# Placement of the two per-layer value/output weight-product steps in the hand-ordered trip of a fused Mamba plus local-attention kernel

A Trainium2 kernel in Tile, reviewed for correctness before it was run.

## The reference

~~~python
import numpy as np
import jax
import jax.numpy as jnp
def _softmax(x, axis=-1):
    return jax.nn.softmax(x, axis=axis)
def _gelu(x):
    return jax.nn.gelu(x, approximate=True)
def _silu(x):
    return jax.nn.silu(x)
def _sigmoid(x):
    return jax.nn.sigmoid(x)
def _layernorm(x, axis=-1, eps=1e-05):
    m = jnp.mean(x, axis=axis, keepdims=True)
    v = jnp.var(x, axis=axis, keepdims=True)
    return (x - m) / jnp.sqrt(v + eps)
def _scatter_add(tgt, idx, src, axis=0):
    return tgt.at[idx].add(src)
def _segment_sum(src, seg, n):
    return jax.ops.segment_sum(src, seg, n)
kernel_name = 'mk_recurrent_d1_jaxref_r8_fcbeb9'
def setup_inputs(seed: int=0):
    np.random.seed(seed)
    _w = jnp.asarray
    def _L0_attn_setup():
        import jax, jax.numpy as jnp
        import numpy as np
        import math
        D_MODEL = 128
        D_INNER = 256
        D_HALF = D_INNER // 2
        D_STATE = 16
        D_CONV = 4
        DT_RANK = 64
        B_SZ = 4
        L = 256
        def _dw_conv(x, w, b):
            y = jax.lax.conv_general_dilated(x, w, window_strides=(1,), padding='SAME', feature_group_count=x.shape[-1], dimension_numbers=('NWC', 'WIO', 'NWC'))
            return y + b
        def _selective_scan(u, delta, A, Bc, Cc, D):
            b, l, d = u.shape
            n = A.shape[1]
            def step(h, inp):
                d_t, u_t, B_t, C_t = inp
                dA = jnp.exp(d_t[..., None] * A)
                h = dA * h + (d_t * u_t)[..., None] * B_t[:, None, :]
                y = jnp.einsum('bdn,bn->bd', h, C_t)
                return (h, y)
            h0 = jnp.zeros((b, d, n), u.dtype)
            xs = (jnp.moveaxis(delta, 1, 0), jnp.moveaxis(u, 1, 0), jnp.moveaxis(Bc, 1, 0), jnp.moveaxis(Cc, 1, 0))
            _, ys = jax.lax.scan(step, h0, xs)
            return jnp.moveaxis(ys, 0, 1) + u * D
        key = jax.random.key(seed)
        ks = jax.random.split(key, 12)
        x = jax.random.normal(ks[0], (B_SZ, L, D_MODEL), jnp.float32)
        W_in = jax.random.normal(ks[1], (D_MODEL, D_INNER), jnp.float32) * D_MODEL ** (-0.5)
        conv_x_w = jax.random.normal(ks[2], (D_CONV, 1, D_HALF), jnp.float32) * D_CONV ** (-0.5)
        conv_x_b = jnp.zeros((D_HALF,), jnp.float32)
        conv_z_w = jax.random.normal(ks[3], (D_CONV, 1, D_HALF), jnp.float32) * D_CONV ** (-0.5)
        conv_z_b = jnp.zeros((D_HALF,), jnp.float32)
        W_xdbl = jax.random.normal(ks[4], (D_HALF, DT_RANK + 2 * D_STATE), jnp.float32) * D_HALF ** (-0.5)
        dt_init_std = DT_RANK ** (-0.5)
        W_dt = jax.random.uniform(ks[5], (DT_RANK, D_HALF), jnp.float32, -dt_init_std, dt_init_std)
        rand_vals = jax.random.uniform(ks[6], (D_HALF,))
        dt_bias = jnp.exp(rand_vals * (math.log(0.1) - math.log(0.001)) + math.log(0.001))
        dt_bias = jnp.clip(dt_bias, 0.0001)
        inv_dt = dt_bias + jnp.log(-jnp.expm1(-dt_bias))
        D = jnp.ones((D_HALF,), jnp.float32)
        W_out = jax.random.normal(ks[7], (D_INNER, D_MODEL), jnp.float32) * D_INNER ** (-0.5)
        b_out = jnp.zeros((D_MODEL,), jnp.float32)
        return dict(x=x, W_in=W_in, conv_x_w=conv_x_w, conv_x_b=conv_x_b, conv_z_w=conv_z_w, conv_z_b=conv_z_b, W_xdbl=W_xdbl, W_dt=W_dt, inv_dt=inv_dt, D=D, W_out=W_out, b_out=b_out)
    _L0_attn_in = _L0_attn_setup()
    def _L0_ffn_setup():
        import jax, jax.numpy as jnp
        import numpy as np
        DIM = 128
        DEPTH = 6
        HEADS = 16
        DIM_HEAD = 64
        WINDOW = 32
        INNER = HEADS * DIM_HEAD
        DIM_INNER = int(DIM * 4 * 2 / 3)
        QK_SCALE = 8.0
        def shift_tokens(t):
            a, s = jnp.split(t, 2, -1)
            s = jnp.pad(s, ((0, 0), (1, 0), (0, 0)))[:, :-1]
            return jnp.concatenate([a, s], -1)
        def l2norm(t):
            return t / jnp.maximum(jnp.linalg.norm(t, axis=-1, keepdims=True), 1e-12)
        def rotate_half(x):
            x1, x2 = jnp.split(x, 2, -1)
            return jnp.concatenate([-x2, x1], -1)
        def rotary_tables(n):
            half = jnp.arange(0, DIM_HEAD, 2, dtype=jnp.float32)
            inv_freq = 1.0 / 10000.0 ** (half / DIM_HEAD)
            t = jnp.arange(n, dtype=jnp.float32)
            freqs = t[:, None] * inv_freq[None, :]
            freqs = jnp.concatenate([freqs, freqs], -1)
            base_scale = (half + 0.4 * DIM_HEAD) / (1.4 * DIM_HEAD)
            power = (t - n // 2) / (WINDOW // 2)
            scale = base_scale[None, :] ** power[:, None]
            scale = jnp.concatenate([scale, scale], -1)
            return (freqs, scale)
        def local_attention(q, k, v):
            b, h, n, d = q.shape
            w = WINDOW
            nw = n // w
            bq = q.reshape(b, h, nw, w, d)
            bk = k.reshape(b, h, nw, w, d)
            bv = v.reshape(b, h, nw, w, d)
            def look(t):
                p = jnp.pad(t, ((0, 0), (0, 0), (1, 0), (0, 0), (0, 0)))
                return jnp.concatenate([p[:, :, :nw], p[:, :, 1:]], axis=3)
            bk2, bv2 = (look(bk), look(bv))
            seq = jnp.arange(n).reshape(nw, w)
            seq_p = jnp.pad(seq, ((1, 0), (0, 0)), constant_values=-1)
            jt = jnp.concatenate([seq_p[:nw], seq_p[1:]], axis=1)
            it = seq[:, :, None]
            jb = jt[:, None, :]
            mask = (it < jb) | (it > jb + w) | (jb == -1)
            sim = jnp.einsum('bhwie,bhwje->bhwij', bq, bk2) * QK_SCALE
            sim = jnp.where(mask, -jnp.finfo(sim.dtype).max, sim)
            attn = jax.nn.softmax(sim, -1)
            out = jnp.einsum('bhwij,bhwje->bhwie', attn, bv2)
            return out.reshape(b, h, n, d)
        def attn_layer(x, Wqkv, qs, ksc, Wo):
            b, n, _ = x.shape
            qkv = x @ Wqkv
            q, k, v = jnp.split(qkv, 3, -1)
            sh = lambda t: t.reshape(b, n, HEADS, DIM_HEAD).transpose(0, 2, 1, 3)
            q, k, v = (sh(q), sh(k), sh(v))
            q = l2norm(q) * qs
            k = l2norm(k) * ksc
            freqs, scale = rotary_tables(n)
            cos, sin = (jnp.cos(freqs), jnp.sin(freqs))
            q = q * cos * scale + rotate_half(q) * sin * scale
            inv = 1.0 / scale
            k = k * cos * inv + rotate_half(k) * sin * inv
            out = local_attention(q, k, v)
            out = out.transpose(0, 2, 1, 3).reshape(b, n, INNER)
            return out @ Wo
        def ffn_layer(x, g, bln, W1, b1, W2, b2):
            mu = x.mean(-1, keepdims=True)
            var = ((x - mu) ** 2).mean(-1, keepdims=True)
            xn = (x - mu) / jnp.sqrt(var + 1e-05) * g + bln
            hg = xn @ W1 + b1
            a, gate = jnp.split(hg, 2, -1)
            return a * jax.nn.gelu(gate, approximate=False) @ W2 + b2
        key = jax.random.key(seed)
        ks = jax.random.split(key, 8)
        B, N = (2, 256)
        init = lambda k, shape: jax.random.normal(k, shape, jnp.float32) * 0.02
        return {'x': jax.random.normal(ks[0], (B, N, DIM), jnp.float32), 'Wqkv': init(ks[1], (DEPTH, DIM, 3 * INNER)), 'q_scale': jnp.ones((DEPTH, DIM_HEAD), jnp.float32), 'k_scale': jnp.ones((DEPTH, DIM_HEAD), jnp.float32), 'Wo': init(ks[2], (DEPTH, INNER, DIM)), 'ln_g': jnp.ones((DEPTH, DIM), jnp.float32), 'ln_b': jnp.zeros((DEPTH, DIM), jnp.float32), 'W1': init(ks[3], (DEPTH, DIM, 2 * DIM_INNER)), 'b1': jnp.zeros((DEPTH, 2 * DIM_INNER), jnp.float32), 'W2': init(ks[4], (DEPTH, DIM_INNER, DIM)), 'b2': jnp.zeros((DEPTH, DIM), jnp.float32)}
    _L0_ffn_in = _L0_ffn_setup()
    _d = {'L0_attn_x': _L0_attn_in['x'], 'L0_attn_W_in': _L0_attn_in['W_in'], 'L0_attn_conv_x_w': _L0_attn_in['conv_x_w'], 'L0_attn_conv_x_b': _L0_attn_in['conv_x_b'], 'L0_attn_conv_z_w': _L0_attn_in['conv_z_w'], 'L0_attn_conv_z_b': _L0_attn_in['conv_z_b'], 'L0_attn_W_xdbl': _L0_attn_in['W_xdbl'], 'L0_attn_W_dt': _L0_attn_in['W_dt'], 'L0_attn_inv_dt': _L0_attn_in['inv_dt'], 'L0_attn_D': _L0_attn_in['D'], 'L0_attn_W_out': _L0_attn_in['W_out'], 'L0_attn_b_out': _L0_attn_in['b_out'], 'L0_ffn_Wqkv': _L0_ffn_in['Wqkv'], 'L0_ffn_q_scale': _L0_ffn_in['q_scale'], 'L0_ffn_k_scale': _L0_ffn_in['k_scale'], 'L0_ffn_Wo': _L0_ffn_in['Wo'], 'L0_ffn_ln_g': _L0_ffn_in['ln_g'], 'L0_ffn_ln_b': _L0_ffn_in['ln_b'], 'L0_ffn_W1': _L0_ffn_in['W1'], 'L0_ffn_b1': _L0_ffn_in['b1'], 'L0_ffn_W2': _L0_ffn_in['W2'], 'L0_ffn_b2': _L0_ffn_in['b2']}
    _x0 = _d['L0_attn_x']
    _d['L0_attn_x'] = jax.random.normal(jax.random.fold_in(jax.random.key(seed), 1), (16, 256, 128), dtype=_x0.dtype)
    del _x0
    return _d
def reference(L0_attn_x, L0_attn_W_in, L0_attn_conv_x_w, L0_attn_conv_x_b, L0_attn_conv_z_w, L0_attn_conv_z_b, L0_attn_W_xdbl, L0_attn_W_dt, L0_attn_inv_dt, L0_attn_D, L0_attn_W_out, L0_attn_b_out, L0_ffn_Wqkv, L0_ffn_q_scale, L0_ffn_k_scale, L0_ffn_Wo, L0_ffn_ln_g, L0_ffn_ln_b, L0_ffn_W1, L0_ffn_b1, L0_ffn_W2, L0_ffn_b2):
    def _L0_attn_ref(x, W_in, conv_x_w, conv_x_b, conv_z_w, conv_z_b, W_xdbl, W_dt, inv_dt, D, W_out, b_out):
        import jax, jax.numpy as jnp
        import numpy as np
        import math
        D_MODEL = 128
        D_INNER = 256
        D_HALF = D_INNER // 2
        D_STATE = 16
        D_CONV = 4
        DT_RANK = 64
        B_SZ = 4
        L = 256
        def _dw_conv(x, w, b):
            y = jax.lax.conv_general_dilated(x, w, window_strides=(1,), padding='SAME', feature_group_count=x.shape[-1], dimension_numbers=('NWC', 'WIO', 'NWC'))
            return y + b
        def _selective_scan(u, delta, A, Bc, Cc, D):
            b, l, d = u.shape
            n = A.shape[1]
            def step(h, inp):
                d_t, u_t, B_t, C_t = inp
                dA = jnp.exp(d_t[..., None] * A)
                h = dA * h + (d_t * u_t)[..., None] * B_t[:, None, :]
                y = jnp.einsum('bdn,bn->bd', h, C_t)
                return (h, y)
            h0 = jnp.zeros((b, d, n), u.dtype)
            xs = (jnp.moveaxis(delta, 1, 0), jnp.moveaxis(u, 1, 0), jnp.moveaxis(Bc, 1, 0), jnp.moveaxis(Cc, 1, 0))
            _, ys = jax.lax.scan(step, h0, xs)
            return jnp.moveaxis(ys, 0, 1) + u * D
        xz = x @ W_in
        xs, z = jnp.split(xz, 2, axis=-1)
        A = -jnp.tile(jnp.arange(1, D_STATE + 1, dtype=jnp.float32), (D_HALF, 1))
        xs = jax.nn.silu(_dw_conv(xs, conv_x_w, conv_x_b))
        z = jax.nn.silu(_dw_conv(z, conv_z_w, conv_z_b))
        x_dbl = xs @ W_xdbl
        dt_low, Bc, Cc = jnp.split(x_dbl, [DT_RANK, DT_RANK + D_STATE], axis=-1)
        dt = dt_low @ W_dt + inv_dt
        delta = jax.nn.softplus(dt + inv_dt)
        y = _selective_scan(xs, delta, A, Bc, Cc, D)
        y = jnp.concatenate([y, z], axis=-1)
        return y @ W_out + b_out
    def _L0_ffn_ref(x, Wqkv, q_scale, k_scale, Wo, ln_g, ln_b, W1, b1, W2, b2):
        import jax, jax.numpy as jnp
        import numpy as np
        DIM = 128
        DEPTH = 6
        HEADS = 16
        DIM_HEAD = 64
        WINDOW = 32
        INNER = HEADS * DIM_HEAD
        DIM_INNER = int(DIM * 4 * 2 / 3)
        QK_SCALE = 8.0
        def shift_tokens(t):
            a, s = jnp.split(t, 2, -1)
            s = jnp.pad(s, ((0, 0), (1, 0), (0, 0)))[:, :-1]
            return jnp.concatenate([a, s], -1)
        def l2norm(t):
            return t / jnp.maximum(jnp.linalg.norm(t, axis=-1, keepdims=True), 1e-12)
        def rotate_half(x):
            x1, x2 = jnp.split(x, 2, -1)
            return jnp.concatenate([-x2, x1], -1)
        def rotary_tables(n):
            half = jnp.arange(0, DIM_HEAD, 2, dtype=jnp.float32)
            inv_freq = 1.0 / 10000.0 ** (half / DIM_HEAD)
            t = jnp.arange(n, dtype=jnp.float32)
            freqs = t[:, None] * inv_freq[None, :]
            freqs = jnp.concatenate([freqs, freqs], -1)
            base_scale = (half + 0.4 * DIM_HEAD) / (1.4 * DIM_HEAD)
            power = (t - n // 2) / (WINDOW // 2)
            scale = base_scale[None, :] ** power[:, None]
            scale = jnp.concatenate([scale, scale], -1)
            return (freqs, scale)
        def local_attention(q, k, v):
            b, h, n, d = q.shape
            w = WINDOW
            nw = n // w
            bq = q.reshape(b, h, nw, w, d)
            bk = k.reshape(b, h, nw, w, d)
            bv = v.reshape(b, h, nw, w, d)
            def look(t):
                p = jnp.pad(t, ((0, 0), (0, 0), (1, 0), (0, 0), (0, 0)))
                return jnp.concatenate([p[:, :, :nw], p[:, :, 1:]], axis=3)
            bk2, bv2 = (look(bk), look(bv))
            seq = jnp.arange(n).reshape(nw, w)
            seq_p = jnp.pad(seq, ((1, 0), (0, 0)), constant_values=-1)
            jt = jnp.concatenate([seq_p[:nw], seq_p[1:]], axis=1)
            it = seq[:, :, None]
            jb = jt[:, None, :]
            mask = (it < jb) | (it > jb + w) | (jb == -1)
            sim = jnp.einsum('bhwie,bhwje->bhwij', bq, bk2) * QK_SCALE
            sim = jnp.where(mask, -jnp.finfo(sim.dtype).max, sim)
            attn = jax.nn.softmax(sim, -1)
            out = jnp.einsum('bhwij,bhwje->bhwie', attn, bv2)
            return out.reshape(b, h, n, d)
        def attn_layer(x, Wqkv, qs, ksc, Wo):
            b, n, _ = x.shape
            qkv = x @ Wqkv
            q, k, v = jnp.split(qkv, 3, -1)
            sh = lambda t: t.reshape(b, n, HEADS, DIM_HEAD).transpose(0, 2, 1, 3)
            q, k, v = (sh(q), sh(k), sh(v))
            q = l2norm(q) * qs
            k = l2norm(k) * ksc
            freqs, scale = rotary_tables(n)
            cos, sin = (jnp.cos(freqs), jnp.sin(freqs))
            q = q * cos * scale + rotate_half(q) * sin * scale
            inv = 1.0 / scale
            k = k * cos * inv + rotate_half(k) * sin * inv
            out = local_attention(q, k, v)
            out = out.transpose(0, 2, 1, 3).reshape(b, n, INNER)
            return out @ Wo
        def ffn_layer(x, g, bln, W1, b1, W2, b2):
            mu = x.mean(-1, keepdims=True)
            var = ((x - mu) ** 2).mean(-1, keepdims=True)
            xn = (x - mu) / jnp.sqrt(var + 1e-05) * g + bln
            hg = xn @ W1 + b1
            a, gate = jnp.split(hg, 2, -1)
            return a * jax.nn.gelu(gate, approximate=False) @ W2 + b2
        for i in range(DEPTH):
            x = attn_layer(shift_tokens(x), Wqkv[i], q_scale[i], k_scale[i], Wo[i]) + x
            x = ffn_layer(shift_tokens(x), ln_g[i], ln_b[i], W1[i], b1[i], W2[i], b2[i]) + x
        return x
    x = L0_attn_x
    xn = _layernorm(x, axis=-1)
    s = _L0_attn_ref(xn, L0_attn_W_in, L0_attn_conv_x_w, L0_attn_conv_x_b, L0_attn_conv_z_w, L0_attn_conv_z_b, L0_attn_W_xdbl, L0_attn_W_dt, L0_attn_inv_dt, L0_attn_D, L0_attn_W_out, L0_attn_b_out)
    g = _silu(_L0_ffn_ref(xn, L0_ffn_Wqkv, L0_ffn_q_scale, L0_ffn_k_scale, L0_ffn_Wo, L0_ffn_ln_g, L0_ffn_ln_b, L0_ffn_W1, L0_ffn_b1, L0_ffn_W2, L0_ffn_b2))
    x = x + s * g
    return x
_drawn_inputs = setup_inputs
def setup_inputs(seed=0):
    import zlib
    import numpy as np
    out = dict(_drawn_inputs(seed))
    spreads = {'L0_attn_conv_x_b': (0.0, 0.325),
     'L0_attn_conv_z_b': (0.0, 2.0),
     'L0_attn_D': (1.0, 0.6),
     'L0_attn_b_out': (0.0, 2.0),
     'L0_ffn_q_scale': (1.0, 0.6),
     'L0_ffn_k_scale': (1.0, 0.6),
     'L0_ffn_ln_g': (1.0, 0.6),
     'L0_ffn_ln_b': (0.0, 0.8),
     'L0_ffn_b1': (0.0, 0.8),
     'L0_ffn_b2': (0.0, 0.1)}
    factors = {'L0_attn_W_xdbl': 5.262,
     'L0_attn_W_dt': 8.0,
     'L0_attn_inv_dt': 7.51,
     'L0_ffn_W1': 5.052,
     'L0_ffn_W2': 4.97,
     'L0_attn_conv_z_w': 8.0}
    for name, (base, spread) in spreads.items():
        noise = np.random.default_rng([zlib.crc32(name.encode()), seed]).standard_normal(out[name].shape)
        drawn = base * np.exp(spread * noise) if base else spread * noise
        out[name] = jnp.asarray(drawn.astype(out[name].dtype))
    for name, factor in factors.items():
        out[name] = (out[name] * factor).astype(out[name].dtype)
    return out
~~~

## The kernel before

This version deadlocked:

~~~text
DeadlockException: Deadlock detected!
Tile pm_608 (needed by I-609, InstMatmult from kernel.py::372) is waiting for a slot of tag 'a' of pool 'pst' (bufs=1); all of that tag's slots are held by pz_599.
If the tiles on a line above must be live at the same time, raise bufs= for their tag or give some of them another tag.
  line 775, in kernel: with tile.TileContext(nc) as tc:
~~~

~~~python
from contextlib import ExitStack
import concourse.bass as bass
import concourse.tile as tile
from concourse import mybir
from concourse._compat import with_exitstack
from concourse.masks import make_identity
FP = mybir.dt.float32
BF = mybir.dt.bfloat16
I32 = mybir.dt.int32
AF = mybir.ActivationFunctionType
ALU = mybir.AluOpType
AX = mybir.AxisListType
B, L, DM = 16, 256, 128
NT = B * L
DEPTH = 6
H, DH, W = 16, 64, 32
NP = H // 2
DI = 341
CH = [(0, 128), (128, 128), (256, DI - 256)]
NS, DTR = 16, 64
G = 512
NG = NT // G
NB = L // 128
@with_exitstack
def tile_kernel(ctx: ExitStack, tc: tile.TileContext, a, out):
    nc = tc.nc
    PSUM = bass.MemoryType.PSUM
    const = ctx.enter_context(tc.tile_pool(name="const", bufs=1))
    wts = ctx.enter_context(tc.tile_pool(name="wts", bufs=1))
    p = ctx.enter_context(tc.tile_pool(name="at", bufs=1))
    ff = ctx.enter_context(tc.tile_pool(name="ff", bufs=1))
    mb = ctx.enter_context(tc.tile_pool(name="mb", bufs=1))
    far = ctx.enter_context(tc.tile_pool(name="far", bufs=2, space=bass.MemoryType.DRAM))
    pst = ctx.enter_context(tc.tile_pool(name="pst", bufs=1, space=PSUM))
    psz = ctx.enter_context(tc.tile_pool(name="psz", bufs=2, space=PSUM))
    where = dict(m="a", z1="a", z2="c", q="b", k="b", v="c", qT="c", kT="a", s="c", w="b", av="a", o="a", h="cab")
    def pair(name, which):
        return pst.tile([128, 1024], FP, name=name, tag=which)
    def bank(name):
        return psz.tile([128, G], FP, name=name, tag="z")
    xflat = const.tile([128, W + B * (L + 1)], FP, name="xT")
    xT = xflat[:, W:].rearrange("p (b t) -> p b t", b=B)
    nc.gpsimd.memset(xflat[:, 0:W], 0.0)
    nc.gpsimd.memset(xT[64:128, :, 0:1], 0.0)
    halves = ((slice(0, 64), 0), (slice(64, 128), 1))
    x_rows = a["x"].rearrange("(n p) d -> p n d", p=128)
    out_rows = out.rearrange("(n p) d -> p n d", p=128)
    ident = const.tile([128, 128], FP, name="ident")
    make_identity(nc, ident)
    mhalf = const.tile([128, 4], FP, name="mhalf")
    nc.gpsimd.memset(mhalf, -0.5)
    wqk_of, wvo_of, mix_of, ffw_of, qks_of, tab_of = {}, {}, {}, {}, {}, {}
    def load_wqk(layer, i):
        w = wts.tile([128, H * DH], FP, name="wqk", bufs=4)
        nc.sync.dma_start(out=w, in_=a["Wqk"][layer, :, i * 1024 : (i + 1) * 1024])
        wqk_of[layer, i] = w
    def load_qks(layer):
        qks = wts.tile([128, 4 * DH], FP, name="qks")
        nc.sync.dma_start(out=qks, in_=a["qks"][layer].partition_broadcast(128))
        qks_of[layer] = qks
    def load_first(g):
        xt = ff.tile([128, 4, DM], FP, name="first", bufs=2)
        nc.sync.dma_start(out=xt, in_=x_rows[:, 4 * g : 4 * g + 4, :])
        return xt
    first_rows = [load_first(0)]
    load_wqk(0, 0)
    load_qks(0)
    load_wqk(0, 1)
    first_rows.append(load_first(1))
    rot = const.tile([128, NB, 4, DH], FP, name="rot")
    nc.scalar.dma_start(out=rot, in_=a["rot"])
    mask_f = ff.tile([128, 3, 64], FP, name="mask_f", tag="gl", bufs=2)
    nc.scalar.dma_start(out=mask_f, in_=a["mask"])
    mp = const.tile([128, 5], FP, name="mp")
    w_in = ff.tile([128, 2 * DM], FP, name="w_in", tag="gl", bufs=2)
    taps = p.tile([128, 4, 2 * DM], FP, name="taps", tag="at", bufs=2)
    w_xd = const.tile([128, DTR + 2 * NS], FP, name="w_xd")
    w_dt = const.tile([DTR, DM], FP, name="w_dt")
    w_out = const.tile([128, 2, DM], FP, name="w_out")
    lnp = const.tile([128, 2, DEPTH], FP, name="lnp")
    b1 = const.tile([128, DEPTH, 6], FP, name="b1")
    b2 = const.tile([128, DEPTH], FP, name="b2")
    for to, what in (
        (taps, a["taps"].partition_broadcast(128)),
        (w_in, a["W_in"]),
        (mp, a["mp"]),
        (w_xd, a["W_xdbl"]),
        (w_dt, a["W_dt"]),
        (w_out, a["W_out"].rearrange("(c p) m -> p c m", p=128)),
        (lnp, a["ln"]),
        (b1, a["b1"]),
        (b2, a["b2"]),
    ):
        nc.sync.dma_start(out=to, in_=what)
    mask = const.tile([128, 3, 64], BF, name="mask")
    ident_h = const.tile([128, 128], BF, name="ident_h")
    w_conv = const.tile([128, 4, 2 * DM], FP, name="w_conv")
    twice = const.tile([128, 1], FP, name="twice")
    def make_constants():
        nc.vector.tensor_tensor(twice, mp[:, 2:3], mp[:, 2:3], ALU.add)
        nc.vector.tensor_copy(ident_h, ident)
        nc.vector.tensor_copy(mask, mask_f)
        nc.vector.tensor_tensor(
            w_conv, taps, w_in.unsqueeze(1).to_broadcast([128, 4, 2 * DM]), ALU.mult
        )
    def load_wvo(layer):
        two = []
        for name in ("WvT", "Wo"):
            w = wts.tile([128, NP, DM], FP, name=name)
            nc.sync.dma_start(out=w, in_=a[name][layer].rearrange("(c p) m -> p c m", p=128))
            two.append(w)
        wvo_of[layer] = two
    def load_ffn_weights(layer):
        w1 = wts.tile([128, 2 * DI], FP, name="w1")
        nc.sync.dma_start(out=w1, in_=a["W1"][layer])
        w2 = wts.tile([128, 3, DM], FP, name="w2")
        for c, (c0, n) in enumerate(CH):
            nc.sync.dma_start(out=w2[0:n, c, :], in_=a["W2"][layer, c0 : c0 + n, :])
        ffw_of[layer] = w1, w2
    def make_tab(layer):
        tab = wts.tile([128, NB, 4 * DH], FP, name="tab", bufs=2)
        nc.vector.tensor_tensor(
            tab,
            rot.rearrange("p n f d -> p n (f d)"),
            qks_of[layer].unsqueeze(1).to_broadcast([128, NB, 4 * DH]),
            ALU.mult,
        )
        tab_of[layer] = tab
    def bn_rows(pool, mv, xt, which):
        for i in which:
            st = pool.tile([128, 6], FP, name="st", bufs=2)
            nc.vector.bn_stats(st, xt[:, i, :])
            nc.vector.bn_aggr(mv[:, i, :], st)
    def row_rstd(pool, mv):
        rstd = pool.tile([128, 4], FP, name="rstd", bufs=2)
        nc.gpsimd.tensor_scalar(rstd, mv[:, :, 1], 1e-5, None, ALU.add)
        nc.gpsimd.tensor_tensor(rstd, rstd, mhalf, ALU.pow)
        return rstd
    def row_stats(pool, xt):
        mv = pool.tile([128, 4, 2], FP, name="mv", bufs=2)
        bn_rows(pool, mv, xt, range(4))
        return mv, row_rstd(pool, mv)
    def normed(to, xt, mv, rstd):
        for i in range(4):
            nc.vector.tensor_scalar(
                to[:, i, :], xt[:, i, :], mv[:, i, 0:1], rstd[:, i : i + 1],
                ALU.subtract, ALU.mult,
            )
    def turned(xt, name):
        pt = bank(name)
        for i in range(4):
            nc.tensor.transpose(pt[:, i * 128 : (i + 1) * 128], xt[:, i, :], ident)
        return pt
    xn_of = {}
    def first_norm(g):
        if len(first_rows) <= g:
            first_rows.append(load_first(g))
        xt = first_rows[g]
        yield
        stats = row_stats(ff, xt)
        yield
        normed(xt, xt, *stats)
        yield
        pt = turned(xt, "pt1")
        xn_of[g] = far.tile([128, G], FP, name="xn", bufs=NG)
        for hh, o in halves:
            at = xT[hh, 2 * g : 2 * g + 2, o : o + L]
            nc.scalar.copy(at, pt[hh].rearrange("p (s t) -> p s t", s=2))
            nc.sync.dma_start(out=xn_of[g][hh].rearrange("p (s t) -> p s t", s=2), in_=at)
        yield
    pads = [const.tile([128, 2, L + 3], FP, name=f"pad{i}") for i in range(2)]
    for t in pads:
        nc.gpsimd.memset(t[:, :, 0:1], 0.0)
        nc.gpsimd.memset(t[:, :, L + 1 : L + 3], 0.0)
    s_of = {}
    def before_scan(g, to):
        pad = pads[g % 2]
        nc.sync.dma_start(
            out=pad[:, :, 1 : L + 1], in_=xn_of[g].rearrange("p (s t) -> p s t", s=2)
        )
        yield
        cvs = []
        for half in range(2):
            pz = bank("pz")
            for k in range(4):
                nc.tensor.matmul(
                    pz.rearrange("p (s t) -> p s t", s=2),
                    w_conv[:, k, half * 128 : (half + 1) * 128],
                    pad[:, :, k : k + L],
                    start=(k == 0),
                    stop=(k == 3),
                )
            cv = mb.tile([128, G], FP, name=f"cv{half}")
            nc.scalar.activation(cv, pz, AF.Identity, bias=mp[:, half : half + 1])
            cvs.append(cv)
            yield
        for cv in cvs:
            nc.scalar.activation(cv, cv, AF.Silu)
        u, z = cvs
        to["z"] = far.tile([128, G], FP, name="z")
        nc.sync.dma_start(out=to["z"], in_=z)
        yield
        pl = bank("pl")
        nc.tensor.matmul(pl[0 : DTR + 2 * NS], w_xd, u, start=True, stop=True)
        low = mb.tile([DTR + 2 * NS, G], FP, name="low", tag="w")
        nc.scalar.copy(low, pl[0 : DTR + 2 * NS])
        rows = to["rows"] = far.tile([2, NS, G], FP, name="rows")
        nc.sync.dma_start(
            out=rows.rearrange("r n t -> (r n) t"), in_=low[DTR : DTR + 2 * NS]
        )
        yield
        pd = bank("pd")
        nc.tensor.matmul(pd, w_dt, low[0:DTR], start=True, stop=True)
        delta = mb.tile([128, G], FP, name="v", bufs=2)
        nc.scalar.activation(delta, pd, AF.Softplus, bias=twice)
        yield
        du = mb.tile([128, G], FP, name="du", bufs=2)
        nc.vector.tensor_tensor(du, delta, u, ALU.mult)
        nc.gpsimd.memset(delta[:, L : L + 1], 1e30)
        y = mb.tile([128, G], FP, name="y", bufs=2)
        nc.vector.tensor_scalar_mul(y, u, mp[:, 3:4])
        to.update(delta=delta, du=du, y=y)
        yield
    of, bc, dA, hs = {}, {}, {}, {}
    now = [None, None]
    def bring():
        g, n = now
        if n + 2 < NS:
            bc[n + 2] = mb.tile([128, 2, G], FP, name="bc", bufs=3)
            nc.sync.dma_start(
                out=bc[n + 2], in_=of[g]["rows"][:, n + 2, :].partition_broadcast(128)
            )
        if n == NS - 1:
            of[g]["zt"] = mb.tile([128, G], FP, name="z", tag="w")
            nc.sync.dma_start(out=of[g]["zt"], in_=of[g]["z"])
    def weigh():
        g, n = now
        if 0 < n <= NS:
            y = of[g]["y"]
            nc.gpsimd.tensor_tensor(hs[n - 1], bc[n - 1][:, 1, :], hs[n - 1], ALU.mult)
            nc.gpsimd.tensor_tensor(y, y, hs[n - 1], ALU.add)
    def advance():
        g, n = now
        if 0 <= n < NS:
            hs[n] = mb.tile([128, G], FP, name="hs", bufs=2)
            nc.vector.tensor_tensor_scan(
                hs[n], dA[n], bc[n][:, 0, :], 0.0, ALU.mult, ALU.add
            )
    def decay():
        g, n = now
        if 0 <= n + 1 < NS:
            dA[n + 1] = mb.tile([128, G], FP, name="dA", bufs=2)
            nc.scalar.activation(dA[n + 1], of[g]["delta"], AF.Exp, scale=-float(n + 2))
    def drive():
        g, n = now
        if 0 <= n + 1 < NS:
            nc.gpsimd.tensor_tensor(
                bc[n + 1][:, 0, :], bc[n + 1][:, 0, :], of[g]["du"], ALU.mult
            )
    def put_out():
        g, n = now
        if n == NS + 1:
            y = of[g]["y"]
            po = bank("po")
            nc.tensor.matmul(po, w_out[:, 0, :], y, start=True, stop=False)
            nc.tensor.matmul(po, w_out[:, 1, :], of[g]["zt"], start=False, stop=True)
            nc.scalar.activation(y, po, AF.Identity, bias=mp[:, 4:5])
            s_of[g] = far.tile([128, G], FP, name="s", bufs=NG)
            nc.sync.dma_start(out=s_of[g], in_=y)
    def feed_forward(layer, g):
        if g == 0:
            load_ffn_weights(layer)
        w1, w2 = ffw_of[layer]
        yield
        yield
        pt = bank("pt1")
        for i in range(4):
            c0 = (i % NB) * 128
            nc.tensor.transpose(
                pt[:, i * 128 : (i + 1) * 128], xT[:, 2 * g + i // NB, c0 : c0 + 128], ident
            )
        pt = pt.rearrange("p (n d) -> p n d", n=4)
        stats = row_stats(ff, pt)
        yield
        xt = ff.tile([128, 4, DM], FP, name="xt")
        normed(xt, pt, *stats)
        yield
        yield
        pt = turned(xt, "pt1")
        xn = ff.tile([128, G], FP, name="xn")
        nc.scalar.activation(
            xn, pt, AF.Identity,
            bias=lnp[:, 1, layer : layer + 1], scale=lnp[:, 0, layer : layer + 1],
        )
        yield
        yield
        yield
        u = ff.tile([128, 3, G], FP, name="u")
        for c, (c0, n) in enumerate(CH):
            ph = pair("ph", where["h"][c])
            for i in range(2):
                nc.tensor.matmul(
                    ph[0:n, i * G : (i + 1) * G],
                    w1[:, i * DI + c0 : i * DI + c0 + n],
                    xn,
                    start=True,
                    stop=True,
                )
            gl = ff.tile([128, G], FP, name="gl", bufs=2)
            nc.scalar.activation(
                gl[0:n], ph[0:n, G : 2 * G], AF.Gelu, bias=b1[0:n, layer, 3 + c : 4 + c]
            )
            nc.vector.scalar_tensor_tensor(
                u[0:n, c, :],
                ph[0:n, 0:G],
                b1[0:n, layer, c : c + 1],
                gl[0:n],
                ALU.add,
                ALU.mult,
            )
        yield
        yield
        po = bank("po")
        for c, (c0, n) in enumerate(CH):
            nc.tensor.matmul(po, w2[0:n, c, :], u[0:n, c, :], start=(c == 0), stop=(c == 2))
        for hh, o in halves:
            res = xT[hh, 2 * g : 2 * g + 2, o : o + L]
            nc.vector.scalar_tensor_tensor(
                res,
                po[hh].rearrange("p (s t) -> p s t", s=2),
                b2[hh, layer : layer + 1],
                res,
                ALU.add,
                ALU.add,
            )
        if layer == DEPTH - 1:
            ending.append(g)
        yield
    def end(g):
        xr = ff.tile([128, 4, DM], FP, name="xr", tag="xt")
        nc.sync.dma_start(out=xr, in_=x_rows[:, 4 * g : 4 * g + 4, :])
        sT = ff.tile([128, G], FP, name="sT", tag="gl", bufs=2)
        nc.sync.dma_start(out=sT, in_=s_of[g])
        sg = ff.tile([128, 2, L], FP, name="xn")
        for hh, o in halves:
            nc.scalar.activation(sg[hh], xT[hh, 2 * g : 2 * g + 2, o : o + L], AF.Silu)
        sg = sg.rearrange("p s t -> p (s t)")
        nc.vector.tensor_tensor(sg, sg, sT, ALU.mult)
        pt = bank("pt1")
        for i in range(4):
            cc = slice(i * 128, (i + 1) * 128)
            nc.tensor.transpose(pt[:, cc], sg[:, cc], ident)
        nc.vector.tensor_tensor(xr, pt.rearrange("p (n d) -> p n d", n=4), xr, ALU.add)
        nc.sync.dma_start(out=out_rows[:, 4 * g : 4 * g + 4, :], in_=xr)
    BL = B * NB
    blocks = [dict(layer=n // BL, s=n % BL // NB, blk=n % NB) for n in range(DEPTH * BL)]
    kTs = [const.tile([128, NP, W + L], FP, name=f"kT{i}") for i in range(2)]
    for t in kTs:
        nc.gpsimd.memset(t[:, :, 0:W], 0.0)
    def mix(half):
        n = now_at[0]
        if n < 0 or n % BL:
            return
        layer = n // BL
        wvT, wo = wvo_of[layer]
        if half == 0:
            mix_of[layer] = wts.tile([128, 2, NP, DM], FP, name="mix")
        pm = pair("pm", where["m"]).rearrange("p (r c m) -> p r c m", r=2, c=4)
        for i in range(4):
            for r in range(2):
                rr, c = slice(r * 64, (r + 1) * 64), 4 * half + i
                nc.tensor.matmul(pm[:, r, i, :], wvT[rr, c, :], wo[rr, c, :], start=True, stop=True)
        nc.scalar.copy(mix_of[layer][:, :, 4 * half : 4 * half + 4, :], pm)
    def project(n, i):
        b = blocks[n]
        wq = wqk_of[b["layer"], i]
        pq = b["pq", i] = pair("pq", where["qk"[i] if n >= 3 else "qw"[i]])
        xb = xT[:, b["s"], b["blk"] * 128 : (b["blk"] + 1) * 128]
        for c in range(2):
            cc = slice(c * 512, (c + 1) * 512)
            nc.tensor.matmul(pq[:, cc], xb, wq[:, cc], start=True, stop=True)
    def square(n, i):
        b = blocks[n]
        b["sq", i] = p.tile([128, 1024], FP, name="sq", bufs=2)
        nc.scalar.activation(b["sq", i], b["pq", i], AF.Square)
    def table(n, i, j):
        b = blocks[n]
        return tab_of[b["layer"]][:, b["blk"], (2 * i + j) * DH : (2 * i + j + 1) * DH]
    def rotate(n, i):
        b = blocks[n]
        t1 = b["qk", i] = p.tile([128, 1024], FP, name="t1", bufs=6)
        nc.vector.tensor_tensor(
            t1.rearrange("p (h d) -> p h d", h=H),
            b["pq", i].rearrange("p (h d) -> p h d", h=H),
            table(n, i, 0).unsqueeze(1).to_broadcast([128, H, DH]),
            ALU.mult,
        )
    def rotate2(n, i):
        b = blocks[n]
        t2 = b["t2", i] = p.tile([128, 1024], FP, name="t2", bufs=2)
        nc.vector.tensor_tensor(
            t2.rearrange("p (h f d) -> p h f d", h=H, f=2),
            b["pq", i].rearrange("p (h f d) -> p h f d", h=H, f=2)[:, :, ::-1, :],
            table(n, i, 1).rearrange("p (f d) -> p f d", f=2)
            .unsqueeze(1)
            .to_broadcast([128, H, 2, DH // 2]),
            ALU.mult,
        )
    def add(n, i):
        b = blocks[n]
        nc.gpsimd.dma_start(out=b["qk", i], in_=b["t2", i], accum_op=ALU.add)
    def windows(n):
        b = blocks[n]
        px = bank("px")
        c0 = W + b["s"] * (L + 1) + b["blk"] * 128
        for i in range(2):
            nc.tensor.transpose(
                px[:, i * 128 : (i + 1) * 128], xflat[:, c0 - i * W : c0 - i * W + 128], ident
            )
        b["xw"] = p.tile([128, 2, DM], FP, name="xw", bufs=2)
        nc.scalar.copy(b["xw"].rearrange("p i d -> p (i d)"), px[:, 0:256])
    def lengths(n, i):
        b = blocks[n]
        if i == 0:
            b["ss"] = blocks[n - 1]["ss"] if n % 2 else p.tile([128, 4 * H], FP, name="ss", bufs=2)
        j = 2 * (n % 2) + i
        nc.vector.tensor_reduce(
            b["ss"][:, j * H : (j + 1) * H],
            b["sq", i].rearrange("p (h d) -> p h d", h=H),
            AX.X,
            ALU.add,
        )
    def guess(n):
        ss = blocks[n]["ss"]
        nc.vector.tensor_scalar_max(ss, ss, 1e-24)
        y = p.tile([128, 4 * H], FP, name="y", bufs=2)
        yi = y.bitcast(I32)
        nc.vector.tensor_scalar(yi, ss.bitcast(I32), 1, None, ALU.logical_shift_right)
        nc.vector.tensor_scalar(yi, yi, -1.0, float(0x5F3759DF), ALU.mult, ALU.add)
        blocks[n - 1]["inv"] = blocks[n]["inv"] = y
    def refine(n):
        ss, y = blocks[n]["ss"], blocks[n]["inv"]
        t = p.tile([128, 4 * H], FP, name="t", bufs=2)
        for _ in range(3):
            nc.gpsimd.tensor_tensor(t, y, y, ALU.mult)
            nc.gpsimd.tensor_tensor(t, t, ss, ALU.mult)
            nc.gpsimd.tensor_scalar(t, t, -0.5, 1.5, ALU.mult, ALU.add)
            nc.gpsimd.tensor_tensor(y, y, t, ALU.mult)
    def scale(n, i):
        b = blocks[n]
        j = 2 * (n % 2) + i
        t3 = b["qk", i].rearrange("p (h d) -> p h d", h=H)
        nc.gpsimd.tensor_tensor(
            t3,
            t3,
            b["inv"][:, j * H : (j + 1) * H].unsqueeze(2).to_broadcast([128, H, DH]),
            ALU.mult,
        )
    def transposed(of, pt):
        for c in range(NP):
            cc = slice(c * 128, (c + 1) * 128)
            nc.tensor.transpose(pt[:, cc], of[:, cc], ident)
        return pt
    def evict(to, pt):
        nc.scalar.copy(to, pt.rearrange("p (c t) -> p c t", c=NP))
    def turn(n, i):
        b = blocks[n]
        b["pt", i] = transposed(b["qk", i], pair("pt", where[("qT", "kT")[i]]))
    def turned_q(n):
        b = blocks[n]
        b["qT"] = p.tile([128, NP, 128], FP, name="qT")
        evict(b["qT"], b["pt", 0])
    def turned_k(n):
        b = blocks[n]
        blk = b["blk"]
        b["kT"] = kTs[b["s"] % 2]
        evict(b["kT"][:, :, W + blk * 128 : W + (blk + 1) * 128], b["pt", 1])
    def score(n):
        b = blocks[n]
        blk, qT, kT = b["blk"], b["qT"], b["kT"]
        pscore = b["ps"] = pair("pscore", where["s"])
        sc4 = pscore.rearrange("p (r c k) -> p r c k", r=2, c=NP)
        for j in range(4):
            for r in range(2):
                jj, ii = slice(j * W, (j + 1) * W), slice((j + r) % 4 * W, ((j + r) % 4 + 1) * W)
                nc.tensor.matmul(
                    sc4[jj, r],
                    ident_h[ii, ii],
                    mask[ii, r if blk == 0 else 2, :].unsqueeze(1).to_broadcast([W, NP, 64]),
                    start=True,
                    stop=False,
                    skip_group_check=True,
                )
        for c in range(NP):
            for j in range(4):
                jj = slice(j * W, (j + 1) * W)
                k0 = blk * 128 + j * W
                for r in range(2):
                    rr = slice(r * 64, (r + 1) * 64)
                    nc.tensor.matmul(
                        sc4[jj, r, c, :],
                        qT[rr, c, jj],
                        kT[rr, c, k0 : k0 + 64],
                        start=False,
                        stop=True,
                        skip_group_check=True,
                    )
    def greatest(n):
        b = blocks[n]
        pscore = b["ps"]
        top = b["top"] = p.tile([128, 2, NP], FP, name="top", bufs=2)
        nc.vector.tensor_reduce(
            top.rearrange("p r c -> p (r c)"),
            pscore.rearrange("p (h k) -> p h k", h=H),
            AX.X,
            ALU.max,
        )
    def subtract(n):
        b = blocks[n]
        at = b["at"] = p.tile([128, 1024], FP, name="at", bufs=2)
        nc.vector.tensor_tensor(
            at.rearrange("p (f h k) -> p h f k", f=2, h=H),
            b["ps"].rearrange("p (h f k) -> p h f k", h=H, f=2),
            b["top"].rearrange("p r c -> p (r c)").unsqueeze(2).unsqueeze(3)
            .to_broadcast([128, H, 2, W]),
            ALU.subtract,
        )
    def soften(n):
        at = blocks[n]["at"]
        nc.scalar.activation(at, at, AF.Exp)
    def sums(n):
        b = blocks[n]
        den = b["den"] = p.tile([128, H], FP, name="den", bufs=2)
        nc.vector.tensor_reduce(
            den, b["at"].rearrange("p (f h k) -> p h f k", f=2, h=H), AX.XY, ALU.add
        )
        nc.vector.reciprocal(den, den)
    def share(n):
        b = blocks[n]
        at = b["at"].rearrange("p (f h k) -> p f h k", f=2, h=H)
        nc.gpsimd.tensor_tensor(
            at, at, b["den"].unsqueeze(1).unsqueeze(3).to_broadcast([128, 2, H, W]), ALU.mult
        )
    def swap(n):
        b = blocks[n]
        b["aT"] = p.tile([128, 2, H * W], FP, name="aT")
        nc.vector.transpose(b["aT"].rearrange("p f x -> p (f x)"), b["at"])
    def attend(n):
        b = blocks[n]
        aT, xw = b["aT"], b["xw"]
        b["pz"] = [pair("pz", where["z1"]), pair("pz", where["z2"])]
        for f in (1, 0):
            for j in range(4):
                jj = slice(j * W, (j + 1) * W)
                lone = j == 0 and b["blk"] == 0
                if f == 0 and lone:
                    continue
                nc.tensor.matmul(
                    b["pz"][j // 2][:, j % 2 * 512 : (j % 2 + 1) * 512],
                    xw[jj, 1 - f, :],
                    aT[jj, f, :],
                    start=(f == 1),
                    stop=(f == 0 or lone),
                )
    def keep(n, i):
        b = blocks[n]
        if i == 0:
            if b["blk"] == 0:
                b["z"] = p.tile([128, H, L], FP, name="z")
            else:
                b["z"] = blocks[n - 1]["z"]
        t0 = b["blk"] * 128 + i * 2 * W
        nc.scalar.copy(
            b["z"][:, :, t0 : t0 + 2 * W].rearrange("p h (j q) -> p j h q", j=2),
            b["pz"][i].rearrange("p (j h q) -> p j h q", j=2, h=H),
        )
    def close(n):
        b = blocks[n]
        mixed = mix_of[b["layer"]].rearrange("p r c m -> p (r c) m")
        pw = b["pw"] = bank("pw")
        for h in range(H):
            nc.tensor.matmul(
                pw[:, 0:L], mixed[:, h, :], b["z"][:, h, :], start=(h == 0), stop=(h == H - 1)
            )
    def residual(n):
        b = blocks[n]
        pw = b["pw"]
        for hh, o in halves:
            res = xT[hh, b["s"], o : o + L]
            nc.vector.tensor_tensor(res, pw[hh, 0:L], res, ALU.add)
        blocks[n - 1] = blocks[n] = None
    feeds, ending = [], []
    now_at = [0]
    def clock():
        for g in range(NG):
            while "y" not in of[g]:
                yield None, None
            if g + 1 < NG:
                preparing.append(before_scan(g + 1, of.setdefault(g + 1, {})))
            for n in range(-2, NS + 2):
                yield g, n
    preparing = [before_scan(0, of.setdefault(0, {}))]
    scan = clock()
    def prepare():
        next(preparing[-1], None)
    def state(part):
        if now[1] is not None:
            part()
    def norms_on():
        for one in norms[1:]:
            next(one, None)
    def feed():
        if feeds:
            try:
                next(feeds[0])
            except StopIteration:
                feeds.pop(0)
    order = (
        (lengths, 3, 1),
        (guess, 3),
        (feed, None),
        (feed, None),
        (mix, None, 0),
        (share, 0),
        (windows, 0),
        (score, 1),
        (project, 4, 0),
        (square, 4, 0),
        (greatest, 1),
        (subtract, 1),
        (refine, 3),
        (swap, 0),
        (attend, 0),
        (mix, None, 1),
        (keep, 0, 0),
        (soften, 1),
        (scale, 2, 0),
        (rotate, 4, 0),
        (rotate2, 4, 0),
        (prepare, None),
        (keep, 0, 1),
        (scale, 2, 1),
        (lengths, 4, 0),
        (state, None, drive),
        (norms_on, None),
        (project, 4, 1),
        (sums, 1),
        (square, 4, 1),
        (rotate, 4, 1),
        (add, 4, 0),
        (rotate2, 4, 1),
        (feed, None),
        (turn, 2, 0),
        (state, None, decay),
        (turned_q, 2),
        (state, None, bring),
        (turn, 2, 1),
        (state, None, weigh),
        (close, 0),
        (state, None, put_out),
        (state, None, advance),
        (residual, 0),
        (turned_k, 2),
        (add, 4, 1),
    )
    last = DEPTH * BL - 1
    with tc.manual_schedule():
        norms = [first_norm(0), first_norm(1)]
        for _ in norms[0]:
            pass
        make_constants()
        make_tab(0)
        load_wvo(0)
        for n in range(-4, last + 1):
            for g in range(2, NG):
                if n == 3 * g - 9:
                    norms.append(first_norm(g))
            layer = n // BL + 1
            now_at[0] = n
            if 0 < layer < DEPTH:
                if n % BL == BL // 2:
                    load_wqk(layer, 0)
                    load_qks(layer)
                elif n % BL == BL // 2 + 2:
                    load_wqk(layer, 1)
                elif n % BL == BL // 2 + 4:
                    make_tab(layer)
                    load_wvo(layer)
            now[:] = next(scan, (None, None))
            for step, ahead, *args in order:
                if step in (guess, refine, close, residual) and (n + ahead) % 2 == 0:
                    continue
                if ahead is None:
                    step(*args)
                elif 0 <= n + ahead <= last:
                    step(n + ahead, *args)
            if ending:
                end(ending.pop(0))
            if n >= 0 and n % 4 == 3:
                feeds.append(feed_forward(n // BL, n % BL // 4))
        while feeds:
            feed()
        for g in ending:
            end(g)
def _constants():
    import numpy as np
    f = np.float32
    row, key = np.arange(128)[:, None] % W, np.arange(64)[None, :]
    seen = (key >= row) & (key <= row + W)
    first = seen & ((np.arange(128)[:, None] >= W) | (key >= W))
    mask = np.stack([first, np.roll(first, W, 0), seen], 1)
    mask = np.where(mask, f(0), f(-1e30)).astype(f)
    half = np.arange(0, DH, 2, dtype=f)
    inv_freq = f(1) / f(10000) ** (half / f(DH))
    t = np.arange(L, dtype=f)
    freqs = t[:, None] * inv_freq[None, :]
    freqs = np.concatenate([freqs, freqs], -1)
    base = (half + f(0.4 * DH)) / f(1.4 * DH)
    power = (t - f(L // 2)) / f(W // 2)
    scale = base[None, :] ** power[:, None]
    scale = np.concatenate([scale, scale], -1)
    cos, sin = np.cos(freqs), np.sin(freqs)
    sin = np.concatenate([-sin[:, : DH // 2], sin[:, DH // 2 :]], -1)
    inv = f(1) / scale
    inv = f(8) * inv
    rot = np.stack([cos * scale, sin * scale, cos * inv, sin * inv], 1).astype(f)
    rot = rot.reshape(NB, 128, 4, DH).transpose(1, 0, 2, 3)
    return np.ascontiguousarray(mask), np.ascontiguousarray(rot)
def _laid_out(i):
    import numpy as np
    def n(name):
        return np.asarray(i[name])
    mask, rot = _constants()
    qs, ks = n("L0_ffn_q_scale"), n("L0_ffn_k_scale")
    def halves_swapped(s):
        return np.concatenate([s[:, DH // 2 :], s[:, : DH // 2]], -1)
    b1 = np.zeros((128, DEPTH, 6), np.float32)
    for part in range(2):
        for c, (c0, m) in enumerate(CH):
            at = part * DI + c0
            b1[:m, :, 3 * part + c] = n("L0_ffn_b1")[:, at : at + m].T
    taps = np.concatenate([n(f"L0_attn_conv_{k}_w")[:, 0, :] for k in "xz"], 1)
    mp = [n(f"L0_attn_{k}")[:, None] for k in ("conv_x_b", "conv_z_b", "inv_dt", "D", "b_out")]
    arrays = {
        "x": n("L0_attn_x").reshape(NT, DM),
        "W_in": n("L0_attn_W_in"),
        "W_xdbl": n("L0_attn_W_xdbl"),
        "W_dt": n("L0_attn_W_dt"),
        "W_out": n("L0_attn_W_out"),
        "taps": taps,
        "mp": np.concatenate(mp, 1),
        "Wqk": n("L0_ffn_Wqkv")[:, :, 0 : 2 * H * DH],
        "WvT": n("L0_ffn_Wqkv")[:, :, 2 * H * DH :].transpose(0, 2, 1),
        "Wo": n("L0_ffn_Wo"),
        "W1": n("L0_ffn_W1"),
        "W2": n("L0_ffn_W2"),
        "qks": np.concatenate([qs, halves_swapped(qs), ks, halves_swapped(ks)], 1),
        "ln": np.stack([n("L0_ffn_ln_g").T, n("L0_ffn_ln_b").T], 1),
        "b1": b1,
        "b2": n("L0_ffn_b2").T,
        "mask": mask,
        "rot": rot,
    }
    return {k: np.ascontiguousarray(v) for k, v in arrays.items()}
def kernel(**inputs):
    import concourse.bacc as bacc
    from concourse.bass_utils import run_bass_kernel_spmd as run
    nc = bacc.Bacc("TRN2", target_bir_lowering=False, num_devices=1, dynamic_dma_scratch_size=512)
    arrays = _laid_out(inputs)
    aps = {
        k: nc.dram_tensor(f"in_{k}", v.shape, mybir.dt.from_np(v.dtype), kind="ExternalInput").ap()
        for k, v in arrays.items()
    }
    out = nc.dram_tensor("out", (NT, DM), FP, kind="ExternalOutput").ap()
    with tile.TileContext(nc) as tc:
        tile_kernel(tc, aps, out)
    r = run(nc, [{f"in_{k}": v for k, v in arrays.items()}], core_ids=[0])
    return r.results[0]["out"].reshape(B, L, DM)
~~~

## The change

Once per layer the kernel multiplies each head's value weights by its output weights, so that attention can be applied directly to windows of x instead of to projected values. The product is made in two halves. Each half fills a two-bank PSUM pair of tag `a` and is copied by ScalarE into the layer's `mix` tile. The change runs both halves back to back near the start of the trip, while tag `a` is between the key transposes of the last trip and the attention output of this one.

~~~diff
--- before.py
+++ after.py
@@ -620,8 +620,9 @@
         (guess, 3),
         (feed, None),
         (feed, None),
         (mix, None, 0),
+        (mix, None, 1),
         (share, 0),
         (windows, 0),
         (score, 1),
         (project, 4, 0),
@@ -630,9 +631,8 @@
         (subtract, 1),
         (refine, 3),
         (swap, 0),
         (attend, 0),
-        (mix, None, 1),
         (keep, 0, 0),
         (soften, 1),
         (scale, 2, 0),
         (rotate, 4, 0),
~~~

## The check

The check is the build for the chip, then a run in the instruction-level simulator with its race detector on. The run must end, and the outputs must be finite and agree with the reference within bounds. The ways it can end:

A. it passes
B. a data race: two accesses to the same memory (SBUF, PSUM or DRAM) that nothing orders, a PSUM bank conflict among them
C. a semaphore race: a wait that different increments can meet, or an increment or clear that is not ordered with a wait and can change what the wait sees
D. deadlock or hang: instructions wait on each other for ever, whether the build finds the cycle, the simulator stops, or the run times out
E. NaN or inf turns up in an output or on the way
F. wrong values: finite, but they differ from the reference by more than the check allows
G. a read of memory that was never written or still holds another tile's data, or an access out of bounds
H. the build refuses the kernel: no space, an operand or instruction that the hardware rules do not allow, or a check of the builder such as low-precision accumulation
I. the chip stops the program with an error

## The review, before the run

**Old cycle.** `attend` filled tag `a` (`z1="a"`). `mix(1)` then asked for `a`, and its `nc.scalar.copy` stood ahead of `keep(0, 0)` on ScalarE, the only step that frees `a`.

**Tag `a` now.** The trip's order of use is:
- `mix(0)` and `mix(1)`, each with its copy inside the step
- `attend` z1, freed by `keep(0, 0)`
- `ph` in the third `feed`
- `turn(2, 1)`, freed by `turned_k`

Every holder is read before the next first write. The two feeds ahead of `mix` never reach the `ph` segment. A `feed_forward` takes 12 calls, three per trip over four trips, and `ph` falls on call 9, the late feed of its third trip.

**Tags `b` and `c`.**
- `b`: `project(4,0)` to `rotate2(4,0)`, then `project(4,1)` to `rotate2(4,1)`, then `ph`. Safe.
- `c`: `score` to `subtract`, z2 to `keep(0, 1)`, `ph`, `turn(2, 0)` to `turned_q`. Safe.

**Tag `z`, two banks.** `pt1` of `feed_forward` stays live from call 3 to call 4. That spans the end of an even trip, where `close` is skipped, so at most `po` could join it. On odd trips `pw` and `po` make at most two.

**PSUM total.** Three pairs of two banks plus two single banks make eight.

**Mix data.**
- `load_wvo` runs at n%32==20, `mix` at n%32==0, and the first `close` that uses the result at n%32==1.
- The old `mix` tile is last read by `close` one trip earlier.
- Row halves r=0 and r=1 write different banks (`p (r c m)`), and all 1024 columns are written.
- Head order r*8+c matches `sc4` and `z`.

**SBUF rotation.**
- `t1` reaches exactly 6 live tiles at `rotate(4,1)`, with bufs=6.
- `at`, `sq`, `ss`, `y`, `tab` and `wqk` fit their counts.
- `first`, `mv` and `rstd` never exceed two.
- SBUF adds up to about 226 KB of 229 KB and is unchanged.

**`bc`, least trusted for slots.** `bring` at n first writes `bc[n+2]` while `bc[n-1]`, `bc[n]` and `bc[n+1]` hold all three slots. `weigh`, the last reader of `bc[n-1]`, comes later in `order`. A schedule held to one global order would stop here, first at scan n=1 (trip 6). The earlier deadlock at trip 0 would have hidden that.

With order kept per engine it resolves. Only the SP queue waits, and `weigh` on GpSimd needs `hs[n-1]` and `bc[n-1]`, both older. Nothing between the two steps depends on the blocked DMA.

**Unwritten column.** Rows 0:64 of `xT[:, :, L]` are never written. `windows` with i=1, blk 0, s≥1 transposes xT columns s*257-32 onward, which include that column of the previous sequence. The NaN lands in partition 31 of `xw[:, 1, :]`. `attend` skips that piece (`if f == 0 and lone: continue`), so it reaches no sum. It would hurt only if intermediates were checked for NaN.

**Scan and groups.** `before_scan(1)` needs `xn_of[1]` at trip 3 and it exists at trip -1. `s_of[7]` is finished at trip 162, before any `end(7)`. `delta[:, L]` becomes 1e30 only after `du` is formed, so the scan resets cleanly at the sequence boundary.

**xT hazards.** `windows` of both blocks precede `residual`. Each group's feed-forward finishes well before the next layer's `project`.

**Numerics.**
- Data and weights are fp32, with a bf16 0/-1e30 mask.
- The rsqrt guess gets three Newton steps.
- The factor 8 is folded into the key table.
- Each score bank and quadrant is opened once by the mask matmul and accumulated after.

**Chances.** A 0.64, B 0.03, C 0.01, D 0.13, E 0.07, F 0.06, G 0.03, H 0.02, I 0.01.

Forecast: A

## The result

The version produced NaN or inf.

~~~text
NonfiniteError: px_874 has 64 nan elements, 0.1953125%
~~~

## The repair

A later version passed the same check. Against the failing version:

~~~diff
--- before.py
+++ after.py
@@ -42,6 +42,7 @@
     xT = xflat[:, W:].rearrange("p (b t) -> p b t", b=B)
     nc.gpsimd.memset(xflat[:, 0:W], 0.0)
     nc.gpsimd.memset(xT[64:128, :, 0:1], 0.0)
+    nc.gpsimd.memset(xT[0:64, :, L : L + 1], 0.0)
     halves = ((slice(0, 64), 0), (slice(64, 128), 1))
     x_rows = a["x"].rearrange("(n p) d -> p n d", p=128)
     out_rows = out.rearrange("(n p) d -> p n d", p=128)
~~~

## Why

**The fault.** One column of each sequence in `xT` is written only in rows 64:128, and `windows` transposes that column for every sequence but the last.

`xT` gives each of the 16 sequences L + 1 = 257 columns. The pair `halves = ((slice(0, 64), 0), (slice(64, 128), 1))` sends rows 0:64 to columns 0..255 and rows 64:128 to columns 1..256. Two corners are left over:
- Rows 64:128 of column 0 are cleared by `nc.gpsimd.memset(xT[64:128, :, 0:1], 0.0)`.
- Rows 0:64 of column 256 are written by nothing. `first_norm`, `residual` and `feed_forward` all write through the same `halves` and stop at column 255 there. The simulator therefore holds NaN in 64 elements per sequence.

**Who reads it.** `windows` starts at `c0 = W + b["s"] * (L + 1) + b["blk"] * 128` and transposes `xflat[:, c0 - i * W : c0 - i * W + 128]`. With `blk` 0 and i = 1 the slice covers `xT` columns s·257 − 32 to s·257 + 95. Its index 31 is column s·257 − 1, which is column 256 of sequence s − 1.

For s = 0 the slice begins in the cleared pad `xflat[:, 0:W]`. The other slices run over columns 0..127, 128..255 and 96..223 of their own sequence. Only blocks with `blk` 0 and s ≥ 1 are hit, and in code order the first is block 2.

**The message.** The transpose puts that column on partition 31 of `px`, at columns 128..191: 64 elements. `nc.scalar.copy(b["xw"].rearrange("p i d -> p (i d)"), px[:, 0:256])` reads 128 × 256 = 32768 elements, and 64 / 32768 is 0.1953125%, as printed. One transpose alone would cover 16384 elements and the whole bank 65536, so the figure matches the source of the copy.

**Not caused by the change.** The version before has the same `xT`, `halves` and `windows`. It stopped in the build with a deadlock, so its data never flowed. Moving `(mix, None, 1)` removed that deadlock and let the run reach `windows`.

**The repair.** The single added line is `nc.gpsimd.memset(xT[0:64, :, L : L + 1], 0.0)`. It writes exactly the missing corner for all 16 sequences. No later step writes there, so the zero lasts through all six layers.

This removes an unwritten read, but it changes no result. The affected piece is partitions 0..31 of `xw[:, 1, :]`. `attend` uses it only for f = 0 and j = 0, and skips that case under `if f == 0 and lone: continue` when `blk` is 0. The bytes were dead data, and the line makes them finite.

The repaired version passed with nothing else changed. The `mix` order, the slot counts and the numerics therefore have nothing to do with this failure.

**Not settled.** The output does not say which trip `px_874` belongs to. It also does not show why the report names `px` and not the earlier read of `xflat` by the transpose. Leaving the dead 32-row piece out of the transpose and the copy might be another cure; not run.

## On a chip

By the code, the fault would do no harm on a chip: whatever bits lie in that column end on partition 31 of `xw[:, 1, :]`, in the piece that `attend` skips for `blk` 0. The Trainium skill's tensor engine page ("TensorE: Matmul & The Clock Gate") gives a transpose as `in.T @ identity`; even if a NaN spread through such a product, it would stay on that one output partition. No chip run is shown.

## The review in hindsight

The review named the cause and chose another letter. Under "Unwritten column" it gave the rows, the column, the blocks (`blk` 0, s ≥ 1), partition 31 and the skip in `attend`, all correctly.

The wrong step was the weighing: "It would hurt only if intermediates were checked for NaN." That condition was left open as though unlikely, and E got 0.07. The case list printed with the check already says "NaN or inf turns up in an output or on the way". So an argument that the NaN "reaches no sum" could not close the suspicion.

The review had already followed the NaN through the ScalarE copy into `xw`; setting that beside the wording of E would have pointed to E. The copy takes all of `px[:, 0:256]`, with no exception for `blk` 0, so a compute engine is certain to read 64 NaN elements.

The place named as least trusted, the `bc` rotation, held: the repaired version passed with it unchanged. The work on tag `a` was sound as well, since the run got past the build.

## What to carry to other kernels

When a padded layout is written by two halves with different offsets, list both leftover corners and find the line that clears each one. Follow every window that reaches across a row boundary into that padding. Where the simulator fills unwritten memory with NaN and reports it on the way, a later skip does not excuse an earlier full-width copy. After a deadlock that stopped the build is removed, read the whole data path afresh, because none of it has run yet.
